# A change to a kernel

A Trainium2 kernel in Tile. Each change is traced through the code before it is run; then its result is given, and at the end why.

## The inputs

The reference program's inputs, by name, type and shape:

~~~text
L0_attn_hidden_states: float32 [8, 512, 256]
L0_attn_Wq: float32 [256, 256]
L0_attn_Wk: float32 [256, 256]
L0_attn_Wv: float32 [256, 256]
L0_attn_Wb: float32 [4, 256]
L0_attn_conv_q: float32 [256, 4]
L0_attn_conv_k: float32 [256, 4]
L0_attn_conv_v: float32 [256, 4]
L0_attn_fir_s: float32 [4, 64, 3]
L0_attn_fir_m: float32 [4, 64, 15]
L0_attn_fir_l: float32 [4, 64, 63]
L0_attn_gate_w: float32 [4, 5, 256]
L0_attn_gate_b: float32 [4, 5]
L0_attn_log_temp: float32 [4, 1]
L0_attn_eps_param: float32 [4, 1]
L0_attn_norm_w: float32 [64]
L0_attn_Wo: float32 [256, 256]
L0_ffn_weight: float32 [256, 256]
L0_ffn_aux_weight1: float32 [256, 256]
L0_ffn_aux_weight2: float32 [256, 256]
L0_ffn_bias: float32 [256]
L1_attn_Wq: float32 [256, 1024]
L1_attn_bq: float32 [1024]
L1_attn_Wkv: float32 [256, 256]
L1_attn_bkv: float32 [256]
L1_attn_Wo: float32 [1024, 256]
L1_ffn_Wr: float32 [48, 256]
L1_ffn_W1: float32 [48, 4, 256, 256]
L1_ffn_b1: float32 [48, 4, 256]
L1_ffn_W2: float32 [48, 4, 256, 64]
L1_ffn_b2: float32 [48, 4, 64]
L2_attn_Wq: float32 [256, 256]
L2_attn_Wk: float32 [256, 256]
L2_attn_Wv: float32 [256, 256]
L2_attn_Wo: float32 [256, 256]
L2_attn_q_scale: float32 [16]
L2_attn_k_scale: float32 [16]
L2_ffn_w_gate: int32 [768, 256]
L2_ffn_w_up: int32 [768, 256]
L2_ffn_w_down: int32 [256, 768]
L3_attn_W_in: float32 [1024, 256]
L3_attn_W_conv: float32 [512, 1, 4]
L3_attn_b_conv: float32 [512]
L3_attn_W_xproj: float32 [48, 512]
L3_attn_W_dt: float32 [512, 16]
L3_attn_b_dt: float32 [512]
L3_attn_A_log: float32 [512, 16]
L3_attn_D: float32 [512]
L3_attn_W_out: float32 [256, 512]
L3_ffn_w_router: float32 [256, 8]
L3_ffn_w1: float32 [8, 256, 512]
L3_ffn_w3: float32 [8, 256, 512]
L3_ffn_w2: float32 [8, 512, 256]
L3_ffn_ws1: float32 [256, 512]
L3_ffn_ws3: float32 [256, 512]
L3_ffn_ws2: float32 [512, 256]
~~~

## The kernel

This version passes the check below. Parts that the changes do not touch are left out, as marked.

~~~python
import math
from contextlib import ExitStack, contextmanager
from itertools import chain
import concourse.bass as bass
import concourse.tile as tile
from concourse import mybir
from concourse._compat import with_exitstack
F32 = mybir.dt.float32
I32 = mybir.dt.int32
U32 = mybir.dt.uint32
U8 = mybir.dt.uint8
AF = mybir.ActivationFunctionType
# ... lines 13 to 16 left out
P = 128
NB = 8
L = 512
NT = 4
# ... lines 21 to 33 left out
class Kern:
    def __init__(self, ctx, tc, i):
# ... lines 36 to 38 left out
        self.xpool = ctx.enter_context(tc.tile_pool(name="xres", bufs=1))
        self.wpool = ctx.enter_context(tc.tile_pool(name="wts", bufs=1))
        self.small = ctx.enter_context(tc.tile_pool(name="small", bufs=3))
        self.dram = ctx.enter_context(tc.tile_pool(name="dram", bufs=1, space=DRAM))
        self.C = self.const.tile([P, 384], F32, name="C")
        nc.sync.dma_start(out=self.C, in_=i["consts"][:, 0:384])
        self.ident = self.C[:, C_ID:C_ID + 128]
# ... lines 46 to 49 left out
        self.XA = self.xpool.tile([P, NB, NT, D], F32, name="X")
        self.X = [self.XA[:, b] for b in range(NB)]
# ... lines 52 to 72 left out
        for _ in range(3):
# ... lines 74 to 77 left out
    def stats(self, tiles, tag):
# ... lines 79 to 81 left out
        for n, t in enumerate(tiles):
# ... lines 83 to 109 left out
    def norm_T(self, b, pool, psum, ptag, xn=None, dst=None):
# ... lines 111 to 114 left out
        for k in range(2):
            ps = psum.tile([P, L], F32, tag=ptag, name=f"pxT{b}_{k}")
            for n in range(NT):
                nc.tensor.transpose(
                    ps[:, n * P:(n + 1) * P], xn[:, n, k * P:(k + 1) * P], self.ident)
# ... lines 120 to 132 left out
    def add_norm(self, b, ys, pool, tag="yn", halves=(), parts=1):
# ... lines 134 to 138 left out
        for n, ps in enumerate(halves):
# ... lines 140 to 149 left out
    def project_out(self, b, chunks, psum, ptag, pool, tag="yn", leave=False, parts=1):
        nc = self.nc
        ys, halves = [], []
        for half in range(2):
            ps = psum.tile([P, 2, D], F32, tag=ptag, name=f"py{b}_{half}")
            for j in range(2):
                n = 2 * half + j
                for c, (lhsT, rhs) in enumerate(chunks):
# ... lines 158 to 160 left out
                ys.append(ps[:, j, :])
            halves.append(ps)
# ... lines 163 to 175 left out
    K.nc.sync.dma_start(out=w[0:1, 1536:1792], in_=K.i["l0f_b"])
# ... lines 177 to 181 left out
    K.nc.sync.dma_start(out=w[:, 2560:3072], in_=K.i["l1_pe"])
    K.nc.sync.dma_start(out=w[:, 3072:3081], in_=K.i["l1_b"])
    K.nc.sync.dma_start(out=w[0:1, 3088:3216], in_=K.i["l1_bv"])
# ... lines 185 to 189 left out
    K.nc.sync.dma_start(out=w[:, 96:480], in_=K.i["l1f_b1"])
# ... lines 191 to 195 left out
    K.nc.sync.dma_start(out=w[:, 1536:1568], in_=K.i["l2_row"].partition_broadcast(P))
# ... lines 197 to 212 left out
    K.nc.sync.dma_start(out=w[0:16, 3456:3968], in_=K.i["l3_wdt"])
# ... lines 214 to 218 left out
    K.nc.sync.dma_start(out=w[:, 16:24], in_=K.i["consts"][:, C_IOTA:C_IOTA + 8])
def l0_attn(K):
    nc, tc = K.nc, K.tc
    w = K.W["l0_attn"]
    W = w[:, 0:2 * A_END].rearrange("p (k n) -> p k n", k=2)
    row = w[:, 2304:2332]
    H, J, G = 4, 8, 32
    HALF = NB // 2
    with ExitStack() as es:
# ... lines 228 to 233 left out
        fd = dram("fd", G, 3 * 192 * 8)
# ... lines 235 to 237 left out
        q_d, k_d, v_d = (dram(c, NB * P, 1024) for c in "qkv")
        g_d = dram("g", NB * 32, 64)
        pq_d = dram("pq", NB * H, L)
        t_d, tt_d = dram("t", NB * 32, 4096), dram("tt", NB * 32, 4096)
        f_d = dram("f", NB * J, D * 64)
        def window(t, offset, *ap):
            a = t[0:1, 0:1]
            return bass.AP(tensor=a.tensor, offset=a.offset + offset, ap=[list(x) for x in ap])
        wo = w[:, 2400:2912].rearrange("p (k n) -> p k n", k=2)
        for k in range(2):
            nc.vector.tensor_scalar(
                wo[:, k, :], W[:, k, A_O:A_O + D], W[:, k, A_NW:A_NW + 1], None, ALU.mult)
        lg = w[:, 2912:2976].rearrange("p (k n) -> p k n", k=2)
        nc.vector.memset(lg[:, :, 24:32], 0.0)
        nc.vector.tensor_copy(lg[:, :, 0:24], W[:, :, A_BG:A_BG + 24])
        sel = w[:, 2976:3104].rearrange("p (c n) -> p c n", c=4)
        nc.vector.memset(sel, 0.0)
        for r in range(2):
            half = slice(64 * r, 64 * r + 64)
            for c in range(4):
                nc.vector.memset(sel[half, c, 24 + 2 * c + r:25 + 2 * c + r], 1.0)
        itemp = cst.tile([P, H], F32, name="itemp")
        nc.scalar.activation(itemp, row[:, 20:24], AF.Exp, scale=-1.0)
        epsc = cst.tile([P, H], F32, name="epsc")
        nc.vector.tensor_scalar(epsc, row[:, 24:28], 0.0, 0.2, ALU.max, ALU.min)
        c1 = cst.tile([P, H], F32, name="c1")
        nc.vector.tensor_scalar(c1, epsc, -5.0, 1.0, ALU.mult, ALU.add)
        SSK = cst.tile([P, NB, NT, H], F32, name="SSK")
        def inverse(g):
            flat = K.XA[:, HALF * g:HALF * g + HALF].rearrange("p b n d -> p (b n d)")
            T = flat.rearrange("p (i j) -> p i j", i=64)
            nc.sync.dma_start(out=flat, in_=s_d[g * P:(g + 1) * P, :])
            gb = pin.tile([P, 64], F32, tag="gb", name=f"gb{g}")
            nc.sync.dma_start(
                out=gb, in_=window(g_d, g * P * 64, (64, P), (1, 64)))
            gn = pin.tile([P, 64], F32, tag="gn", name=f"gn{g}")
            nc.vector.tensor_scalar(gn, gb, -1.0, None, ALU.mult)
            yield
            def blocks(t, at, *ap):
                return bass.AP(tensor=t.tensor, offset=t.offset + at,
                               ap=[list(t.ap[0])] + [list(x) for x in ap])
            both = blocks(flat, 0, (2080, 2), (64, 32), (1, 32))
            nc.vector.tensor_tensor(
                both, both, blocks(gn, 0, (32, 2), (1, 32), (0, 32)), ALU.mult)
            yield
            for j in range(1, 31):
                r = 31 - j
                tmp = pin.tile([P, 512], F32, tag="tmp", name=f"tmp{g}_{j}")
                tmp = tmp[:, 0:2 * r * j].rearrange("p (q a b) -> p q a b", q=2, a=r)
                low = blocks(flat, 64 * (j + 1), (2080, 2), (64, r), (1, j))
                nc.vector.tensor_tensor(
                    tmp, blocks(flat, 64 * (j + 1) + j, (2080, 2), (64, r), (0, j)),
                    blocks(flat, 64 * j, (2080, 2), (0, r), (1, j)), ALU.mult)
                nc.vector.tensor_tensor(low, low, tmp, ALU.add)
                if j % 2:
                    yield
            nc.vector.tensor_tensor(
                both, both, blocks(gb, 0, (32, 2), (0, 32), (1, 32)), ALU.mult)
            yield True
            nc.gpsimd.affine_select(
# ... lines 298 to 303 stand in the diff
                nc.scalar.copy(tt, T[:, :, 16 * q:16 * q + 16].rearrange("p i j -> p j i"))
                nc.scalar.dma_start(
                    out=tt_d[g * P:(g + 1) * P, 1024 * q:1024 * q + 1024],
                    in_=tt.rearrange("p i j -> p (i j)"))
                yield
        @contextmanager
        def behind():
            with ExitStack() as stack:
                traced = nc.cur_bb.bb.instructions
                for e in (mybir.EngineType.SP, mybir.EngineType.DVE,
                          mybir.EngineType.Activation, mybir.EngineType.Pool):
                    stack.enter_context(tc.issue_after(
                        next(x for x in reversed(traced) if x.engine == e)))
                yield
        def strengths(g, p):
            rw = p.tile([32, 2, 4, 64], F32, tag="rws", name=f"rws{g}")
            for m, at in enumerate((0, 28)):
# ... lines 321 to 326 stand in the diff
            den = rw[:, 1].rearrange("p h t -> p (h t)")
# ... lines 328 to 333 stand in the diff
                    in_=bt[J * b:J * b + J, :])
        TTs = [K.XA[:, 2 * i:2 * i + 2].rearrange("p b n d -> p (b n d)").rearrange(
            "p (n h t) -> p n h t", n=NT, h=H) for i in range(2)]
        def load_tt(b):
            TT = TTs[b if b < 2 else 2 + b % 3]
            if b < 2:
                nc.gpsimd.memset(TT[64:128, :, :, 0:64], 0.0)
            nc.gpsimd.memset(TT[0:64, :, :, 64:128], 0.0)
            for r in range(2):
                half = slice(64 * r, 64 * r + 64)
                nc.sync.dma_start(
                    out=TT[half, :, :, half].rearrange("p n h t -> p (n h) t"),
                    in_=window(tt_d, (b * 32 + r * 16) * 4096,
                               (64, 64), (4096, NT * H), (1, 64)))
# ... lines 348 to 353 stand in the diff
                prw = pool(ef, "pr", 2, space=PSUM)
                zero = p1.tile([32, 1024], F32, tag="S", name="zero")
                nc.gpsimd.memset(zero, 0.0)
                pf = pmm.tile([81, D], F32, tag="mm", name="pfd")
                for c in range(2):
                    nc.tensor.transpose(pf[:, c * P:(c + 1) * P], W[:, c, A_FS:A_FL + 63], K.ident)
                taps_T = p1.tile([81, D], F32, tag="rw", name="taps_T")
                nc.scalar.copy(taps_T, pf)
                for f, (col, taps) in enumerate(((A_FS, 3), (A_FM, 15), (A_FL, 63))):
                    at = 1536 * f + 8 * (P - taps)
                    nc.sync.dma_start(
                        out=window(fd, 1536 * f, (4608, G), (1, 8 * (P - taps))),
                        in_=zero[:, 0:8 * (P - taps)])
                    nc.sync.dma_start(
                        out=window(fd, 1536 * f + 1024, (4608, G), (1, 512)), in_=zero[:, 0:512])
                    nc.sync.dma_start(
                        out=window(fd, at, (8, taps), (4608, G), (1, 8)),
                        in_=taps_T[col - A_FS:col - A_FS + taps].rearrange("u (g c) -> u g c", c=8))
                def front(b):
                    xT = K.norm_T(b, p1, pmm, "mm", dst=p2.tile([P, 2, L], F32, tag="xT", name=f"xT{b}"))
                    pr = prw.tile([32, L], F32, tag="rw", name=f"prw{b}")
                    for k in range(2):
                        nc.tensor.matmul(
                            pr, lhsT=lg[:, k, :], rhs=xT[:, k, :], start=(k == 0), stop=False)
                    qT = p3.tile([P, 2, L], F32, tag="qk", name=f"qT{b}")
                    kT = p3.tile([P, 2, L], F32, tag="qk", name=f"kT{b}")
                    vT = p1.tile([P, 2, 64 + L], F32, tag="vT", name=f"vT{b}")
                    nc.gpsimd.memset(vT[:, :, 0:64], 0.0)
                    for j, (col, dst) in enumerate(
                            ((A_K, kT), (A_Q, qT), (A_V, vT[:, :, 64:64 + L]))):
                        for c in range(2):
                            ps = pmm.tile([P, L], F32, tag="mm", name=f"pj{b}_{j}_{c}")
                            for k in range(2):
                                nc.tensor.matmul(
                                    ps, lhsT=W[:, k, col + c * P:col + (c + 1) * P],
                                    rhs=xT[:, k, :], start=(k == 0), stop=(k == 1))
                            cc = A_CV + 4 * (1, 0, 2)[j]
                            cw = W[:, c, cc:cc + 4]
                            acc = p2.tile([P, L], F32, tag="cacc", name=f"ca{b}_{j}_{c}")
                            nc.scalar.mul(acc, ps, cw[:, 3:4])
                            for s in range(1, 4):
                                nc.vector.scalar_tensor_tensor(
                                    acc[:, s:], ps[:, :L - s], cw[:, 3 - s:4 - s], acc[:, s:],
                                    ALU.mult, ALU.add)
                            nc.scalar.activation(dst[:, c, :], acc, AF.Silu)
                            yield
                            if j < 2:
                                sq = p2.tile([P, L], F32, tag="sq", name=f"sq{b}_{j}_{c}")
                                nc.scalar.activation(sq, dst[:, c, :], AF.Square)
                                nc.tensor.matmul(
                                    pr, lhsT=sel[:, 2 * (1 - j) + c, :], rhs=sq, start=False,
                                    stop=(j == 1 and c == 1))
                    rw = p1.tile([32, L], F32, tag="rw", name=f"rw{b}")
                    nc.scalar.copy(rw, pr)
                    nc.sync.dma_start(
                        out=window(rows_d, b * J * 2048, (64, 32), (2048, J), (1, 64)),
                        in_=rw.rearrange("r (j t) -> r j t", j=J))
                    nc.sync.dma_start(out=q_d[b * P:(b + 1) * P, :], in_=qT.rearrange("p c t -> p (c t)"))
                    nc.sync.dma_start(out=k_d[b * P:(b + 1) * P, :], in_=kT.rearrange("p c t -> p (c t)"))
                    pt = pmm.tile([P, NT, 32], F32, tag="mm", name=f"prt{b}")
                    for n in range(NT):
                        nc.tensor.transpose(
                            pt[:, n, :], rw[:, n * P:(n + 1) * P], K.ident[0:32, 0:32])
                    nc.vector.tensor_copy(SSK[:, b], pt[:, :, 28:32])
                    yield
                    for j in range(0, J, 2):
                        ps = pmm.tile([P, 2, D], F32, tag="mm", name=f"pvw{b}_{j}")
                        for m in range(2):
                            for c in range(2):
                                at = 64 * (j + m)
                                nc.tensor.transpose(
                                    ps[:, m, c * P:(c + 1) * P], vT[:, c, at:at + P], K.ident)
                        nc.scalar.copy(Vw[:, b, j:j + 2, :], ps)
                        yield
                    S = p1.tile([P, NT, H, P], F32, tag="S", name=f"S{b}")
                    for n in range(0, NT, 2):
                        pss = [pmm.tile([P, 2, 2, P], F32, tag="mm", name=f"pkk{b}_{n}_{r}")
                               for r in range(2)]
                        for m in range(2):
                            for c in range(2):
                                for r in range(2):
                                    kh = kT[64 * r:64 * r + 64, c, (n + m) * P:(n + m + 1) * P]
                                    nc.tensor.matmul(
                                        pss[r][:, m, c, :], lhsT=kh, rhs=kh, start=True, stop=True)
                        for r in range(2):
                            nc.scalar.copy(S[:, n:n + 2, r::2, :], pss[r])
                    for r in range(2):
                        half = slice(64 * r, 64 * r + 64)
                        nc.sync.dma_start(
                            out=window(s_d, (b * 32 + r * 16) * 4096,
                                       (64, 64), (4096, NT * H), (1, 64)),
                            in_=S[half, :, :, half].rearrange("p n h t -> p (n h) t"))
                    nc.sync.dma_start(
                        out=s10_d[b * 64:(b + 1) * 64, :].rearrange("p (n h t) -> p n h t", n=NT, h=H),
                        in_=S[64:128, :, :, 0:64])
# ... lines 449 to 492 stand in the diff
                        gz[:, h], gz[:, h],
                        row[:, 5 * h:5 * h + 5, None].to_broadcast([P, 5, 64]), ALU.add)
                    nc.vector.tensor_scalar(gz[:, h], gz[:, h], itemp[:, h:h + 1], None, ALU.mult)
                    nc.vector.tensor_reduce(
                        gm[:, h, :], gz[:, h].rearrange("p f t -> p t f"), AX.X, ALU.max)
                    nc.vector.tensor_tensor(
                        gz[:, h], gz[:, h], gm[:, h, None, :].to_broadcast([P, 5, 64]),
                        ALU.subtract)
                    nc.scalar.activation(gz[:, h], gz[:, h], AF.Exp)
                    nc.vector.tensor_reduce(
                        gm[:, h, :], gz[:, h].rearrange("p f t -> p t f"), AX.X, ALU.add)
                    nc.vector.reciprocal(gm[:, h, :], gm[:, h, :])
                    nc.vector.tensor_scalar(gm[:, h, :], gm[:, h, :], c1[:, h:h + 1], None, ALU.mult)
                    nc.vector.tensor_tensor(
                        gz[:, h], gz[:, h], gm[:, h, None, :].to_broadcast([P, 5, 64]), ALU.mult)
                    nc.vector.tensor_scalar(
                        gt[:, h, 0:3, :], gz[:, h, 0:3, :], epsc[:, h:h + 1], None, ALU.add)
                    nc.vector.tensor_scalar(
                        gt[:, h, 3, :], gz[:, h, 4, :], epsc[:, h:h + 1], None, ALU.add)
                def query_scales():
                    nc.vector.tensor_scalar(
                        ssq, rw_all[:, 20:24, :].rearrange("p h t -> p (h t)"), 1e-6, None, ALU.add)
                    rq = K.rsqrt(ssq, 256, "rq", p1)
                    rq = rq.rearrange("p (h t) -> p h t", h=H)
                    for h in range(H):
                        nc.vector.scalar_tensor_tensor(
                            rq[:, h, :], gz[:, h, 3, :], epsc[:, h:h + 1], rq[:, h, :],
                            ALU.add, ALU.mult)
                    for b in range(NB):
                        nc.sync.dma_start(
                            out=window(pq_d, b * H * L, (64, J), (L, H), (1, 64)),
                            in_=rq[J * b:J * b + J])
                def value_scales():
                    sk = SSK.rearrange("p b n h -> p (b n h)")
# ... lines 527 to 539 stand in the diff
                    for half in range(2):
                        ps = pmm.tile([P, 2, 4, 64], F32, tag="fir", name=f"pf{g}_{half}")
                        for m in range(2):
                            for r in range(2):
                                c = 4 * r + 2 * half + m
# ... lines 545 to 557 stand in the diff
                    nc.gpsimd.tensor_tensor(s2, s1[:, :, 0, :], s1[:, :, 1, :], ALU.add)
                    for r in range(2):
# ... lines 560 to 587 stand in the diff
        pmm = pool(es, "pm2", 3, space=PSUM)
        pst = pool(es, "pst", 2, space=PSUM)
        pseq = pool(es, "ps", 3, space=PSUM)
        for i in range(3):
            t = p1.tile([P, NT, H, P], F32, name=f"TT{i}")
            nc.gpsimd.memset(t[64:128, :, :, 0:64], 0.0)
            TTs.append(t)
        Us = []
        ones2 = p1.tile([P, P], F32, name="ones2")
        nc.gpsimd.memset(ones2, 0.0)
        for r in range(2):
            half = slice(64 * r, 64 * r + 64)
            nc.gpsimd.memset(ones2[half, half], -0.5 / 64)
        T1s = [p1.tile([P, NT, H, 32], F32, name=f"T1{i}") for i in range(2)]
        W21s = [p1.tile([P, NT, H, 32], F32, name=f"W21{i}") for i in range(2)]
        for i in range(2):
            t = p1.tile([P, 2, H, 64], F32, name=f"U{i}")
            nc.gpsimd.memset(t, 0.0)
            Us.append(t)
        states = []
        for i in range(4):
            t = p1.tile([P, 2, P], F32, name=f"state{i}")
            nc.gpsimd.memset(t, 0.0)
            states.append(t)
        def loads(b):
            TT = TTs[b if b < 2 else 2 + b % 3]
            TS = p2.tile([P, NT, H, 64], F32, tag="TS", name=f"TS{b}")
            if b > 1:
                load_tt(b)
            nc.sync.dma_start(
                out=T1s[b % 2][64:96].rearrange("p n h t -> p (n h) t"),
                in_=window(t_d, (b * 32 + 16) * 4096, (64, 32), (4096, NT * H), (1, 32)))
            nc.sync.dma_start(
                out=TS[0:64].rearrange("p n h t -> p (n h) t"),
                in_=window(t_d, b * 32 * 4096, (64, 64), (4096, NT * H), (1, 64)))
            nc.sync.dma_start(
                out=TS[64:128].rearrange("p n h t -> p (n h t)"), in_=s10_d[b * 64:(b + 1) * 64, :])
            qT = p2.tile([P, 2, L], F32, tag="qT", name=f"bq{b}", bufs=3)
            kT = p2.tile([P, 2, L], F32, tag="kT", name=f"bk{b}", bufs=3)
            PQ = p1.tile([P, 2, L], F32, tag="PQ", name=f"PQ{b}")
            V = p2.tile([P, NT, D], F32, tag="V", name=f"bv{b}")
            F = p2.tile([P, 2, L], F32, tag="F", name=f"bf{b}")
            nc.sync.dma_start(out=kT.rearrange("p c t -> p (c t)"), in_=k_d[b * P:(b + 1) * P, :])
            nc.sync.dma_start(out=qT.rearrange("p c t -> p (c t)"), in_=q_d[b * P:(b + 1) * P, :])
            for r in range(2):
                nc.sync.dma_start(
                    out=PQ[64 * r:64 * r + 64],
                    in_=window(pq_d, (b * H + r) * L, (0, 64), (2 * L, 2), (1, L)))
            nc.sync.dma_start(out=V.rearrange("p n d -> p (n d)"), in_=v_d[b * P:(b + 1) * P, :])
            for c in range(2):
                nc.sync.dma_start(
                    out=F[:, c, :].rearrange("p (j t) -> p j t", j=J),
                    in_=window(f_d, b * J * D * 64 + c * P * 64, (64, P), (D * 64, J), (1, 64)))
            nc.gpsimd.tensor_tensor(qT, qT, PQ, ALU.mult)
            return TT, TS, qT, kT, V, F
        def back(b, TT, TS, qT, kT, V, F):
            T1, W21 = T1s[b % 2], W21s[b % 2]
# ... lines 645 to 669 left out
            nc.scalar.mul(TS[two[0], :, :, 0:32], px[two[0]], -1.0)
            nc.vector.tensor_scalar(TT[one[0], :, :, two[0]], px[one[0]], -1.0, None, ALU.mult)
            nc.scalar.mul(TT[one[1], :, :, two[1]], px[one[1]], -1.0)
            yield
            for m in range(2):
# ... lines 675 to 690 left out
                nc.scalar.mul(TT[0:64, ns, :, 64:128], ps, -1.0)
                yield
            oT = p1.tile([P, 2, L], F32, tag="oT", name=f"oT{b}", bufs=2)
            sq = p1.tile([P, 2, L], F32, tag="sq", name=f"sq{b}", bufs=2)
            S = None
            for n in range(NT):
                u_ = f"{b}_{n}"
                tok = slice(n * P, (n + 1) * P)
                if n % 2 == 0:
                    att = p2.tile([P, 2, H, P], F32, tag="at", name="at" + u_)
# ... lines 701 to 710 left out
                    for r in range(2):
                        nc.vector.tensor_tensor(
                            att[:, :, r::2, :], pss[r],
                            K.up[:, None, None, :].to_broadcast([P, 2, 2, P]), ALU.mult)
                at = att[:, n % 2]
                if n < NT - 1:
                    pk = pmm.tile([P, D], F32, tag="mm", name="pk" + u_)
                    for c in range(2):
                        nc.tensor.transpose(pk[:, c * P:(c + 1) * P], kT[:, c, tok], K.ident)
                    kt = p2.tile([P, D], F32, tag="kt", name="kt" + u_)
                    nc.scalar.copy(kt, pk)
                R = V[:, n]
                if n > 0:
# ... lines 724 to 728 left out
                    R = p2.tile([P, D], F32, tag="R", name="R" + u_)
# ... lines 730 to 736 left out
                u = p2.tile([P, D], F32, tag="u", name="u" + u_)
# ... lines 738 to 768 left out
            ro = p1.tile([P, 2, L], F32, tag="ro", name=f"ro{b}")
# ... lines 770 to 785 left out
            K.project_out(b, [(oT[:, c, :], wo[:, c, :]) for c in range(2)], pmm, "mm", p1)
        K.log_exp_tables()
        K.log_exp = True
        ahead = {b: loads(b) for b in range(2)}
        live, begun, steps = [back(0, *ahead[0])], 1, 0
        while live:
            for x in list(live):
                if next(x, x) is x:
                    live.remove(x)
            steps += 1
            if begun == 2 and steps % 2:
                with behind():
                    next(inv, None)
            if begun < NB and steps >= 16:
                live.append(back(begun, *ahead[begun]))
                begun, steps = begun + 1, 0
                assert begun < HALF or next(inv, 0) == 0
                if begun < NB:
                    ahead[begun] = loads(begun)
        K.log_exp = False
def l0_ffn(K):
    nc, tc = K.nc, K.tc
    w = K.W["l0_ffn"]
    W = w[:, 0:1536].rearrange("p (k n) -> p k n", k=2)
# ... lines 810 to 826 left out
                ps = ps4.tile([P, 2, D], F32, tag="py", name=f"py{b}_{half}")
# ... lines 828 to 837 left out
def l1_attn(K):
    nc, tc = K.nc, K.tc
    w = K.W["l1_attn"]
    W = w[:, 0:2560].rearrange("p (k n) -> p k n", k=2)
    pe, bq, bv = w[:, 2560:3072], w[:, 3072:3081], w[0:1, 3088:3216]
    H = 8
    ch = K.choice = Choice(K)
    ch.counters()
    with ExitStack() as es:
# ... lines 847 to 861 left out
        def front(b):
            xT = K.norm_T(b, s1, pmm, "mm")
            yield
            QT[b] = sb.tile([P, H, L], F32, tag="QT", name=f"QT{b}")
            kT[b] = sb.tile([P, L], F32, tag="kT", name=f"kT{b}")
            for h in (H, *range(H)):
                ps = pmm.tile([P, L], F32, tag="mm", name=f"pq{b}_{h}")
                for k in range(2):
                    nc.tensor.matmul(
                        ps, lhsT=W[:, k, h * P:(h + 1) * P], rhs=xT[:, k, :],
                        start=(k == 0), stop=(k == 1))
                dst = QT[b][:, h, :] if h < H else kT[b]
                nc.vector.scalar_tensor_tensor(dst, ps, bq[:, h:h + 1], pe, ALU.add, ALU.add)
                if h == H:
                    nc.gpsimd.tensor_scalar(dst, dst, 1.0 / math.sqrt(128), None, ALU.mult)
                yield
            V[b] = sb.tile([P, NT, P], F32, tag="V", name=f"V{b}")
            ps = pmm.tile([P, NT, P], F32, tag="mm", name=f"pv{b}")
            for n in range(NT):
                nc.tensor.matmul(ps[:, n, :], lhsT=K.ones, rhs=bv, start=True, stop=False)
                for k in range(2):
                    nc.tensor.matmul(
                        ps[:, n, :], lhsT=xT[:, k, n * P:(n + 1) * P],
                        rhs=W[:, k, 1152:1280], start=False, stop=(k == 1))
            nc.scalar.copy(V[b], ps)
# ... lines 887 to 901 left out
        def turn(b, h, qt, p, PT):
            pt = pT.tile([P, NT, P], F32, tag="t", name=f"t{b}_{h}_{qt}")
            for kt in range(qt + 1):
                nc.tensor.transpose(pt[:, kt, :], p[:, kt * P:(kt + 1) * P], K.ident)
# ... lines 906 to 932 left out
        for _ in front(0):
            pass
        for b in range(NB):
            for h in range(H):
# ... lines 937 to 940 left out
                if h == 3 and b + 1 < NB:
                    nxt = front(b + 1)
                for qt in range(NT):
                    late.append((b, h, qt, scores(b, h, qt)))
                    if len(late) > 2:
                        behind(*late.pop(0))
                    if qt % 2:
                        next(nxt, None)
                    for _ in range((RATE[b] + 3 - qt) // 4):
                        next(sort, None)
            for _ in nxt:
                pass
        for t in late:
            behind(*t)
        for _ in sort:
            pass
class Choice:
    E, NL, K = 48, 10, 128
    GROUPS = ((0, 1), (2, 3), (4, 5), (6,), (7,))
    def __init__(self, K):
# ... lines 961 to 972 left out
        nc.scalar.dma_start(
            out=self.out_d.rearrange("(n p) d -> p n d", p=P),
            in_=zero[:, None, :].to_broadcast([P, NB * NT, D]))
# ... lines 976 to 980 left out
        for g, seqs in enumerate(self.GROUPS):
# ... lines 982 to 984 left out
        G = len(self.GROUPS)
        self.VV = cst.tile([P, G, k], F32, name="VV")
        self.TAB = cst.tile([P, G, k, 2], F32, name="TAB")
# ... lines 988 to 990 left out
        K, nc = self.kern, self.kern.nc
# ... lines 992 to 1009 left out
    def lists(self, g):
# ... lines 1011 to 1037 left out
        for j, x in enumerate((self.VV[0:E, g, :], odd)):
            last = g == len(self.GROUPS) - 1 and j == 1
            yield from self.merge(x, f"{g}_{j}", last)
    def merge(self, x, uid, last):
# ... lines 1042 to 1048 left out
        while s and not last:
            u = self.sb.tile([E, k], F32, tag="mg", name=f"mg{uid}_{s}")
            a, b = (v.rearrange("p (m h s) -> p m h s", h=2, s=s) for v in (t, u))
            for h, op in enumerate((ALU.min, ALU.max)):
# ... lines 1053 to 1059 left out
    def slots(self, cst, sb, psum, ptag):
        K, nc = self.kern, self.kern.nc
        E, NL, k, G = self.E, self.NL, self.K, len(self.GROUPS)
# ... lines 1063 to 1067 left out
        cnt = cst.tile([P, 2, G], F32, name="cnt")
        for j, op in enumerate((ALU.is_gt, ALU.is_ge)):
            t = cst.tile([P, G, k], F32, name=f"cmp{j}")
# ... lines 1071 to 1074 left out
        both = cst.tile([E, 2, G, 2], F32, name="both")
        nc.vector.tensor_copy(both[:, :, :, 0], cnt[0:E])
        nc.vector.tensor_copy(both[:, :, :, 1], cnt[up])
        gt, ge = (both[:, j].rearrange("p g h -> p (g h)") for j in range(2))
        eq = cst.tile([E, NL], F32, name="eq")
        nc.vector.tensor_tensor(eq, ge, gt, ALU.subtract)
# ... lines 1081 to 1085 left out
        nc.vector.tensor_tensor_scan(end[:, 1:], one, gt, 0.0, ALU.mult, ALU.add)
# ... lines 1087 to 1091 left out
        fe = cst.tile([P, G, 2], F32, name="fe")
# ... lines 1093 to 1095 left out
        at = cst.tile([P, G], F32, name="at")
        nc.vector.tensor_tensor(at, self.start, fe[:, :, 0], ALU.subtract)
        ati = cst.tile([P, G], U32, name="ati")
# ... lines 1099 to 1102 left out
        for g in range(G):
# ... lines 1104 to 1107 left out
            win.append(t)
# ... lines 1109 to 1114 left out
        own = [cst.tile([P, G, k], F32, name=f"own{j}") for j in range(2)]
        for j, op in enumerate((ALU.is_ge, ALU.is_lt)):
            nc.vector.tensor_tensor(
                own[j], self.slot[:, None, :].to_broadcast([P, G, k]),
                fe[:, :, j:j + 1].to_broadcast([P, G, k]), op)
        nc.vector.tensor_tensor(own[0], own[0], own[1], ALU.mult)
        pgot = [psum.tile([P, E], F32, tag=ptag, name=f"pgot{j}") for j in range(2)]
        for j in (1, 0):
            for g, t in enumerate(win):
# ... lines 1124 to 1130 left out
                nc.tensor.matmul(
                    pgot[j], lhsT=v, rhs=self.sel, start=(g == 0), stop=(g == G - 1))
# ... lines 1133 to 1137 left out
    def counters(self):
        K, nc, cst, E, k = self.kern, self.kern.nc, self.cst, self.E, self.K
        G = len(self.GROUPS)
        self.slot = cst.tile([P, k], F32, name="slot")
        self.start = cst.tile([P, G], F32, name="start")
        for t, n, step, m in ((self.slot, k, 1, 0), (self.start, G, k, G * k)):
# ... lines 1144 to 1147 left out
        nc.gpsimd.tensor_tensor(self.sel, K.ident[:, 0:E], K.ident[:, 64:64 + E], ALU.add)
def l1_ffn(K):
# ... lines 1150 to 1153 left out
    with ExitStack() as es:
# ... lines 1155 to 1164 left out
        for _ in ch.lists(len(ch.GROUPS) - 1):
            pass
        wT, iT = ch.slots(cst, sb, pmm, "mm")
        for e in range(E):
# ... lines 1169 to 1179 left out
            for c in range(2):
                nc.tensor.transpose(ps[:, c, :], xg[:, c * P:(c + 1) * P], K.ident)
# ... lines 1182 to 1214 left out
    K.late = late
def l2_attn(K):
    nc, tc = K.nc, K.tc
    w = K.W["l2_attn"]
    W = w[:, 0:1536].rearrange("p (k n) -> p k n", k=2)
    row = w[:, 1536:1568]
    wo = w[:, 2048:2560].rearrange("p (k n) -> p k n", k=2)
    with ExitStack() as es:
# ... lines 1223 to 1241 left out
        def padding(j):
            for t in (qkp, va, mx):
# ... lines 1244 to 1247 left out
                nc.scalar.activation(
                    t[j].rearrange(f"p {names} -> p ({names})"),
                    K.ident[:, 0:1].to_broadcast([P, n]), AF.Identity, scale=0.0)
# ... lines 1251 to 1273 left out
        def moments(tiles, tag):
# ... lines 1275 to 1277 left out
            for n, t in enumerate(tiles):
# ... lines 1279 to 1296 left out
        def front(b, res):
# ... lines 1298 to 1337 left out
            nc.vector.tensor_tensor(
                f, f, half_row[:, None, :].to_broadcast([P, NT, 32]), ALU.mult)
            yield
            for n in range(NT):
                nc.gpsimd.tensor_tensor(
                    QKP[:, n, :, 0:16], QKP[:, n, :, 0:16],
                    f[:, n, :, None].to_broadcast([P, 32, 16]), ALU.mult)
# ... lines 1345 to 1348 left out
            for n in range(NT):
                pv = pmm.tile([P, D], F32, tag="mm", name=f"pv{b}_{n}")
                for k in range(2):
                    nc.tensor.matmul(
                        pv, lhsT=xT[:, k, n * P:(n + 1) * P], rhs=W[:, k, 512:768],
                        start=(k == 0), stop=(k == 1))
                res["v"] = twice_silu(VA[:, n, :, 0:16], pv, 16, f"v{b}_{n}")
                yield
        def turned(src, g, uid):
            ps = pmm.tile([P, L], F32, tag="mm", name="pt" + uid)
            for n in range(NT):
                nc.tensor.transpose(
                    ps[:, n * P:(n + 1) * P],
                    src[:, n, 4 * g:4 * g + 4].rearrange("p h d -> p (h d)"), K.ident)
# ... lines 1363 to 1368 left out
        def keys(i):
# ... lines 1370 to 1374 left out
            for m in range(2):
                nc.gpsimd.tensor_tensor(
                    KZs[i][:, m, :], KT, own[:, m:m + 1].to_broadcast([P, L]), ALU.mult)
        def maxima(i, qt, js):
# ... lines 1379 to 1382 left out
            for j in js:
# ... lines 1384 to 1388 left out
                tiles.append(ps)
# ... lines 1390 to 1399 left out
        def weights(i, kt, js):
# ... lines 1401 to 1407 left out
            for j in js:
# ... lines 1409 to 1413 left out
                tiles.append(ps)
# ... lines 1415 to 1436 left out
        def spread(b, g, OS, O):
            ps = pmm.tile([P, NT * 4, 32], F32, tag="mm", name=f"pot{b}_{g}")
            for n in range(NT):
                nc.tensor.transpose(
                    ps[:, 4 * n:4 * n + 4, :].rearrange("p h d -> p (h d)"),
                    OS[:, n * P:(n + 1) * P], K.ident)
# ... lines 1443 to 1445 left out
            for n in range(NT):
                nc.vector.tensor_tensor(
                    o4[:, n, 4 * g:4 * g + 4, :], ps[:, 4 * n:4 * n + 4, 0:16],
                    rs[:, 4 * n:4 * n + 4, :].to_broadcast([P, 4, 16]), ALU.mult)
        def finish(b, O):
            OT = s1.tile([P, 2, L], F32, tag="OT", name=f"OT{b}")
            for k in range(2):
                ps = pmm.tile([P, L], F32, tag="mm", name=f"pOT{b}_{k}")
                for n in range(NT):
                    nc.tensor.transpose(
                        ps[:, n * P:(n + 1) * P], O[:, n, k * P:(k + 1) * P], K.ident)
# ... lines 1457 to 1471 left out
        fronts = [front(b, res[b]) for b in range(NB)]
# ... lines 1473 to 1491 left out
        def among(s, half):
            b, at = s // 16, (s % 16, half)
            with ExitStack() as stack:
                held(stack)
                if b + 1 < NB:
                    for _ in range(NEXT.get(at, 0)):
                        next(fronts[b + 1], None)
                if b and at in LAST:
                    next(ends[b - 1], None)
        padding(0)
        for _ in fronts[0]:
            pass
# ... lines 1504 to 1537 left out
        for _ in ends[NB - 1]:
            pass
def l3_attn(K):
# ... lines 1541 to 1543 left out
    W = w[:, 2048:2048 + 4 * M_END].rearrange("p (k n) -> p k n", k=4)
    wdt = w[0:16, 3456:3968]
    NS, STEPS = 16, 32
    with ExitStack() as es:
# ... lines 1548 to 1572 left out
        for c in range(4):
            for s in range(5):
                col = M_D if s == 4 else M_CV + 3 - s
                nc.vector.tensor_scalar(
                    dg[:, c, s, :], K.ident, W[:, c, col:col + 1], None, ALU.mult)
# ... lines 1578 to 1584 left out
        def moments(tiles, tag):
# ... lines 1586 to 1589 left out
            for n, x in enumerate(tiles):
# ... lines 1591 to 1615 left out
        def turn_x(b, key="xT"):
# ... lines 1617 to 1619 left out
            for k in range(2):
                ps = pmm.tile([P, L], F32, tag="mm", name=f"p{key}{b}_{k}")
                for n in range(NT):
                    nc.tensor.transpose(
                        ps[:, n * P:(n + 1) * P], xn[:, n, k * P:(k + 1) * P], K.ident)
                out.append((R[b][key][:, k, :], ps))
# ... lines 1626 to 1733 left out
        def gate(b, h):
            for m, y in enumerate(R[b].pop(("y", h))):
# ... lines 1736 to 1738 left out
        def turn_g(b, h):
# ... lines 1740 to 1742 left out
            for c in range(2):
                ps = pmm.tile([P, L], F32, tag="mm", name=f"pg{b}_{h}_{c}")
                for n in range(NT):
                    nc.tensor.transpose(
                        ps[:, n * P:(n + 1) * P], t[:, n, c * P:(c + 1) * P], K.ident)
                out.append((R[b]["g", h][:, c, :], ps))
# ... lines 1749 to 1776 left out
        def spread(k):
            if k < len(order):
# ... lines 1779 to 1786 left out
                on.tensor_tensor(
                    dBs[k], R[b]["du", h], B[:, None, :].to_broadcast([P, 2, L]), ALU.mult)
# ... lines 1789 to 1803 left out
        def weigh(k):
            nc.gpsimd.tensor_tensor(
                hs[k], hs[k], row_C.pop(k)[:, None, :].to_broadcast([P, 2, L]), ALU.mult)
# ... lines 1807 to 1810 left out
        def summed(k):
            b, h, n = order[k]
            t = hs.pop(k)
            for q in range(NT):
                for c in range(2):
                    nc.tensor.matmul(
                        R[b]["y", h][q // 2][:, q % 2, c * P:(c + 1) * P],
                        lhsT=t[:, c, q * P:(q + 1) * P], rhs=K.ident, is_transpose=True,
# ... lines 1819 to 1821 left out
        def in_order(last):
            traced, prev = nc.cur_bb.bb.instructions, {}
            start = next(k for k in reversed(range(len(traced))) if traced[k] is last) + 1
# ... lines 1825 to 1838 left out
        def pieces(b, p):
# ... lines 1840 to 1860 left out
            if b == 0:
                for p0, p1 in ((1, 6), (2, 7), (3, 8), (4, 9), (5, 10)):
                    ffn[p1] = ffn.pop(p0)
# ... lines 1864 to 1870 left out
            if p == 22 and b < NB:
                todo.append((burst, b))
# ... lines 1873 to 1917 left out
        for k in range(len(order) + 17):
# ... lines 1919 to 1928 left out
            elif p == 24 and len(now) > 1:
                now.append(now.pop(0))
# ... lines 1931 to 1946 left out
def l3_ffn(K):
# ... lines 1948 to 1958 left out
    with ExitStack() as es:
# ... lines 1960 to 1969 left out
        def load_weights(src, uid, sel, dst=None):
            ts = []
            for n, (nm, s, k) in enumerate(zip(("w1", "w3", "w2"), src, (2, 2, 4))):
# ... lines 1973 to 1977 left out
                ts.append(t)
            return ts
        def experts(xT, n, ws, pool, uid):
# ... lines 1981 to 1983 left out
            for c in range(0, 4, m):
                pg = []
                for ww in (w1, w3):
# ... lines 1987 to 1992 left out
                    pg.append(ps)
# ... lines 1994 to 1997 left out
        def down(hT, ts, w2, uid):
            ps = pY.tile([P, len(ts), D], F32, tag="y", name=f"y{uid}")
            for j, n in enumerate(ts):
# ... lines 2001 to 2011 left out
        def route(b, sb):
# ... lines 2013 to 2025 left out
            nc.vector.tensor_tensor(g, pl, m[:, :, None].to_broadcast([P, NT, E]), ALU.subtract)
# ... lines 2027 to 2029 left out
            nc.vector.tensor_tensor(g, g, m[:, :, None].to_broadcast([P, NT, E]), ALU.mult)
# ... lines 2031 to 2037 left out
            for j in range(2):
                nc.vector.tensor_scalar(
                    WT[:, j, b * NT:(b + 1) * NT], v8[:, :, j], 2.0 / 3.0, None, ALU.mult)
                nc.vector.tensor_tensor(
                    O[j][:, :, b * NT:(b + 1) * NT].rearrange("p e n -> p n e"),
                    iota[:, None, :].to_broadcast([P, NT, E]),
                    f8[:, :, j:j + 1].to_broadcast([P, NT, E]), ALU.is_equal)
        def places(cst):
            def tile(name, *shape, dtype=F32):
                return cst.tile([P, *shape], dtype, name=name)
# ... lines 2048 to 2059 left out
            for j, t in enumerate((K.up, ones)):
# ... lines 2061 to 2092 left out
            def wide(v):
                return v[:, :, None].to_broadcast([P, E, TT])
# ... lines 2095 to 2115 left out
            for j, (at, n) in enumerate(((0, NBIG), (NBIG, NSMALL))):
                nc.vector.tensor_tensor(
                    ge[:, at:at + n], jf[:, 0:n, None].to_broadcast([P, n, E - 1]),
                    end[:, j, None, 0:E - 1].to_broadcast([P, n, E - 1]), ALU.is_ge)
# ... lines 2120 to 2122 left out
        def table(cst, sb, hi, lo):
# ... lines 2124 to 2135 left out
            for j in range(2):
                for c in range(0, TT, S):
                    A = sb.tile([P, S, P], F32, tag="oa", name=f"oa{j}_{c}")
                    nc.vector.tensor_tensor(
                        A, at[:, None, :].to_broadcast([P, S, P]),
                        lo[:, j, c:c + S, None].to_broadcast([P, S, P]), ALU.is_equal)
                    B = sb.tile([P, S, NH], F32, tag="ob", name=f"ob{j}_{c}")
                    nc.vector.tensor_tensor(
                        B, at[:, None, 0:NH].to_broadcast([P, S, NH]),
                        hi[:, j, c:c + S, None].to_broadcast([P, S, NH]), ALU.is_equal)
                    V = sb.tile([P, S, 2, NH], F32, tag="ov", name=f"ov{j}_{c}")
                    nc.vector.tensor_tensor(
                        V, B[:, :, None, :].to_broadcast([P, S, 2, NH]),
                        val[:, j, c:c + S, :, None].to_broadcast([P, S, 2, NH]), ALU.mult)
# ... lines 2150 to 2177 left out
        def block(j, his, sb):
# ... lines 2179 to 2185 left out
            for n, h in enumerate(his):
# ... lines 2187 to 2190 left out
                for k in range(2):
                    nc.tensor.transpose(
                        ps[:, k, n * P:(n + 1) * P], xb[:, k * P:(k + 1) * P], K.ident)
# ... lines 2194 to 2197 left out
            for n, h in enumerate(his):
# ... lines 2199 to 2206 left out
                given.append(sc)
        spare = K.wslot("spare_attn")[:, 0:3072].rearrange("p (w n) -> p w n", w=3)
        ws = load_weights([i["l3f_s1"], i["l3f_s3"], i["l3f_s2"]], "sh", lambda s: s, spare)
        with ExitStack() as front:
            sb = pool("f", 2, front)
            fc = pool("g", 1, front)
# ... lines 2213 to 2239 left out
def kernel_body(ctx: ExitStack, tc: tile.TileContext, i: dict, out: bass.AP,
                         layers=LAYERS):
    K = Kern(ctx, tc, i)
    layers[0][1](K)
    K.load_x(i["x"])
    for n, (_, _, run) in enumerate(layers):
# ... lines 2246 to 2320 left out
~~~

## The check

Each version is built for the chip and then run in the instruction-level simulator with its race detector on. The run must end, and the outputs must be finite and agree with the reference within bounds. A version can fail by a data race, a semaphore race, a deadlock, NaN or inf, wrong values, a read of memory that it has not written, or a refusal by the build. The simulator fills memory that was never written with NaN and refuses most reads of bytes that still belong to an earlier tile. Tile gives a tile its slot at its first write; tiles of one tag take their slots in the order in which the code first writes them, while other ready work may be reordered; a deadlock over slots is found when the kernel is built. The race detector takes semaphore waits and drains, with what follows from them, as order. Queue order serves between TensorE's matmuls and transposes, except in the row-tile case below; on another engine it does not order a compute instruction's write after an earlier compute instruction's read, whatever the distance. It also counts as data races, when nothing orders them, two engines on one PSUM bank and 32-partition quadrant, reads included; two matmuls from different row tiles of one tiling mode into one bank and quadrant; and two Pool instructions in which different Q7 cores both read or both write the same 16 partitions, the cores being counted from each operand's start partition. A wait on an engine's compute instruction covers its earlier compute instructions. Most reads of SBUF or PSUM bytes last written under another tensor's name are refused, padding included.

## Change 1, to the kernel above

~~~diff
--- before.py
+++ after.py
@@ -298,6 +298,7 @@
                 out=T, in_=T, compare_op=ALU.is_gt, fill=0.0, base=0,
                 pattern=[[1, 64], [-1, 64]], channel_multiplier=0)
             nc.gpsimd.tensor_copy(flat[:, 0:4096:65], gb)
+            yield
             nc.sync.dma_start(out=t_d[g * P:(g + 1) * P, :], in_=flat)
             for q in range(4):
                 tt = pin.tile([P, 16, 64], F32, tag="tt", name=f"tt{g}_{q}", bufs=2)
@@ -321,6 +322,7 @@
                 nc.sync.dma_start(
                     out=rw[:, m].rearrange("p h t -> p (h t)"),
                     in_=rows_d[32 * g:32 * g + 32, at * 64:at * 64 + 256])
+            yield
             bt = p.tile([32, 256], F32, tag="bts", name=f"bts{g}")
             nc.scalar.activation(bt, rw[:, 0].rearrange("p h t -> p (h t)"), AF.Tanh, scale=0.5)
             nc.vector.tensor_scalar(bt, bt, 0.5, 0.5, ALU.mult, ALU.add)
@@ -328,6 +330,7 @@
             nc.vector.tensor_scalar(den, den, 1e-6, None, ALU.add)
             nc.vector.reciprocal(den, den)
             nc.vector.tensor_tensor(bt, bt, den, ALU.mult)
+            yield
             for b in range(HALF):
                 nc.sync.dma_start(
                     out=window(g_d, (HALF * g + b) * 2048, (256, NT), (1024, 2), (1, 256)),
@@ -348,6 +351,24 @@
         with ExitStack() as e1:
             pv = pool(e1, "v", 1)
             Vw = pv.tile([P, NB, J, D], F32, name="Vw")
+            rw_all = pv.tile([P, 24, 64], F32, name="rw_all")
+            gt = pv.tile([P, H, 4, 64], F32, name="gt")
+            gm = pv.tile([P, 256], F32, name="wgm").rearrange("p (h t) -> p h t", h=H)
+            bands = [K.XA[:, HALF + 2 * i:HALF + 2 * i + 2].rearrange(
+                "p b n d -> p (b n d)").rearrange("p (f t c) -> p f t c", f=4, c=8)
+                for i in range(2)]
+            def clear(t):
+                nc.gpsimd.memset(t[:, 0:3], 0.0)
+                nc.vector.tensor_copy(
+                    t[:, 3], K.ident[:, 64:128, None][:, ::-1, :].to_broadcast([P, 64, 8]))
+            def load_band(g):
+                t = bands[g if g < 2 else 2 + g % 3]
+                nc.sync.dma_start(
+                    out=t[:, 2].rearrange("p t c -> p (t c)"),
+                    in_=window(fd, (3 * g + 2) * 1536, (8, P), (1, 512)))
+                nc.sync.dma_start(
+                    out=t[48:128, 0:2].rearrange("p f t c -> p f (t c)"),
+                    in_=window(fd, 3 * g * 1536 + 384, (8, 80), (1536, 2), (1, 512)))
             with ExitStack() as ef:
                 p1, p2, p3 = pool(ef, "a", 1), pool(ef, "b", 2), pool(ef, "d", 3)
                 pmm = pool(ef, "pm", 6, space=PSUM)
@@ -449,44 +470,32 @@
                 inv = iter(())
                 inverted = True
                 for b in range(NB):
-                    for _ in front(b):
+                    for n, _ in enumerate(front(b)):
                         inverted = inverted or next(inv)
+                        if b == NB - 1 and n == 2:
+                            for g in range(2):
+                                clear(bands[g])
+                                load_band(g)
                     if b == HALF - 1:
-                        strengths(0, p1)
+                        for _ in strengths(0, p1):
+                            pass
                         inv = inverse(0)
                         inverted = next(inv)
                 assert inverted
             with ExitStack() as ef:
                 p1, p2 = pool(ef, "fa", 1), pool(ef, "fb", 2)
                 pmm = pool(ef, "pf", 6, space=PSUM)
-                NB_T = 3
                 s1s = p1.tile([P, 4, 2, 64], F32, name="s1")
-                gt = p1.tile([P, H, 4, 64], F32, name="gt")
-                gm = p1.tile([P, 256], F32, name="wgm").rearrange("p (h t) -> p h t", h=H)
                 ssq = p1.tile([P, 256], F32, name="wssq")
-                rw_all = p1.tile([P, 24, 64], F32, name="rw_all")
                 for r in range(2):
                     nc.sync.dma_start(
                         out=rw_all[64 * r:64 * r + 64].rearrange("p r t -> p (r t)"),
                         in_=rows_d[:, 256:28 * 64])
-                toep = []
-                for i in range(NB_T):
-                    t = p1.tile([P, 4, 64, 8], F32, name=f"toep{i}")
-                    nc.gpsimd.memset(t, 0.0)
-                    nc.vector.tensor_copy(
-                        t[:, 3],
-                        K.ident[:, 64:128, None][:, ::-1, :].to_broadcast([P, 64, 8]))
-                    toep.append(t)
-                def load_toep(g):
-                    t = toep[g % NB_T]
-                    nc.sync.dma_start(
-                        out=t[:, 2].rearrange("p t c -> p (t c)"),
-                        in_=window(fd, (3 * g + 2) * 1536, (8, P), (1, 512)))
-                    nc.sync.dma_start(
-                        out=t[48:128, 0:2].rearrange("p f t c -> p f (t c)"),
-                        in_=window(fd, 3 * g * 1536 + 384, (8, 80), (1536, 2), (1, 512)))
-                for g in range(NB_T):
-                    load_toep(g)
+                for i in range(3):
+                    bands.append(p1.tile([P, 4, 64, 8], F32, name=f"band{i}"))
+                    clear(bands[2 + i])
+                for g in range(2, 5):
+                    load_band(g)
                 gz = rw_all[:, 0:20, :].rearrange("p (h f) t -> p h f t", h=H)
                 def gates(h):
                     nc.vector.tensor_tensor(
@@ -527,13 +536,17 @@
                     nc.vector.tensor_scalar(sk, sk, 1e-6, None, ALU.add)
                     rk = K.rsqrt(sk, NB * NT * H, "rk", p1)
                     nc.vector.tensor_tensor(sk, sk, rk, ALU.mult)
-                def scaled_v(b):
-                    vs = p2.tile([P, NT, H, 64], F32, tag="vs", name=f"vs{b}")
-                    nc.vector.tensor_tensor(
-                        vs, Vw[:, b, 1::2, :].rearrange("p n (h d) -> p n h d", h=H),
-                        SSK[:, b, :, :, None].to_broadcast([P, NT, H, 64]), ALU.mult)
-                    nc.scalar.dma_start(
-                        out=v_d[b * P:(b + 1) * P, :], in_=vs.rearrange("p n h d -> p (n h d)"))
+                def scaled_v(b, n):
+                    if n == 0:
+                        vss[b] = p2.tile([P, NT, H, 64], F32, tag="vs", name=f"vs{b}")
+                    vs = vss[b]
+                    for h in range(H):
+                        nc.scalar.mul(
+                            vs[:, n, h, :], Vw[:, b, 2 * n + 1, 64 * h:64 * h + 64],
+                            SSK[:, b, n, h:h + 1])
+                    if n == NT - 1:
+                        nc.scalar.dma_start(
+                            out=v_d[b * P:(b + 1) * P, :], in_=vs.rearrange("p n h d -> p (n h d)"))
                 def filters(g):
                     h = g // 8
                     pr = p2.tile([P, 4, 4, 64], F32, tag="pr", name=f"pr{g}")
@@ -545,13 +558,13 @@
                                 nc.tensor.matmul(
                                     ps[64 * r:64 * r + 64, m],
                                     lhsT=Vw[:, :, :, 8 * g + c].rearrange("p b j -> p (b j)"),
-                                    rhs=toep[g % NB_T][:, :, :, c],
+                                    rhs=bands[g if g < 2 else 2 + g % 3][:, :, :, c],
                                     start=True, stop=True)
                         nc.vector.tensor_tensor(
                             pr[:, 2 * half:2 * half + 2], ps[:, :, :, ::-1],
                             gt[:, h, None].to_broadcast([P, 2, 4, 64]), ALU.mult)
-                    if g + NB_T < G:
-                        load_toep(g + NB_T)
+                    if 2 <= g < G - 3:
+                        load_band(g + 3)
                     s1 = s1s
                     nc.gpsimd.tensor_tensor(s1, pr[:, :, 0:2, :], pr[:, :, 2:4, :], ALU.add)
                     s2 = p2.tile([P, 4, 64], F32, tag="s2", name=f"s2_{g}")
@@ -560,28 +573,29 @@
                         nc.scalar.dma_start(
                             out=f_d[:, (8 * g + 4 * r) * 64:(8 * g + 4 * r + 4) * 64],
                             in_=s2[64 * r:64 * r + 64].rearrange("p c t -> p (c t)"))
+                vss = {}
                 gates(0)
+                value_scales()
                 for g in range(G):
                     filters(g)
                     with behind():
                         if g % 8 == 4 and g < 24:
                             gates(g // 8 + 1)
-                        if g == 2:
-                            value_scales()
                         if g == 22:
                             query_scales()
-                        if g % 4 == 3:
-                            scaled_v(g // 4)
-                        if g == 1:
-                            for _ in inv:
-                                pass
+                        scaled_v(g // NT, g % NT)
+                        if 1 <= g < 7:
+                            next(inv, None)
+                        if g == 7:
+                            assert next(inv, 0) == 0
                             for b in range(2):
                                 load_tt(b)
-                        if g == 4:
-                            strengths(1, p1)
-                        if g == 6:
+                            inv, inverted = strengths(1, p1), True
+                        if 7 <= g < 10:
+                            next(inv, None)
+                        if g == 9:
                             inv, inverted = inverse(1), False
-                        if g >= 6:
+                        if g > 9:
                             inverted = inverted or next(inv)
                 assert inverted
         p1, p2 = pool(es, "ba", 1), pool(es, "bb", 2)
~~~

### Trace

1. Hunks in order.
- Hunk 1: `inverse` gets a `yield` between the Pool `tensor_copy` and the `t_d` DMA.
- Hunks 2 and 3: `strengths` gets two `yield`s and so becomes a generator (tags `rws`, `bts`; DRAM `rows_d`, `g_d`).
- Hunk 4: `rw_all`, `gt` and `gm` move to pool `pv`. `bands[0:2]` are views of `K.XA[:, 4:8]`. `clear` and `load_band` are new.
- Hunk 5: during `front(7)`, at n == 2, bands 0 and 1 are cleared and loaded. `strengths(0, p1)` is iterated. `toep` goes, and three `band{i}` tiles come.
- Hunk 6: `scaled_v(b, n)` runs on ScalarE, in pieces, into `vss[b]` (tag `vs`).
- Hunk 7: `filters` indexes `bands`, and the reload condition changes.
- Hunk 8: `value_scales()` moves ahead of the loop, and the schedule of `inv`, `load_tt`, `strengths(1)` and `inverse(1)` changes.

2. Yields of `inverse`: one after `gn`, one after the `both` multiply, 15 for odd j in 1..29, then `yield True`. That makes `True` the 18th value. After it come the new yield and four in the q loop, so five more, and the 6th call exhausts the generator.

3. Does `inverse(0)` reach `True` in the front phase? The first `next` comes after front(3). Each front yields 6 + 1 + 4 = 11 times, so fronts 4 to 7 offer 44 steps and 17 are needed. `inverted` then stays true and the generator is suspended at `True`. The first `assert inverted` holds.

4. The tail of `inverse(0)` in the filter loop: `if 1 <= g < 7: next(inv, None)` makes six calls. g=1 runs the select and the copy, g=2 the `t_d` DMA and q=0, g=3 to 5 run q=1 to 3, and g=6 exhausts. At g=7 `assert next(inv, 0) == 0` sees 0. Had one yield remained, `None == 0` would fail, but none does. `load_tt(0)` and `load_tt(1)` therefore follow all `tt_d` writes and all reads of XA[:, 0:4] in the trace.

5. `strengths(1, p1)` has two yields: g=7 issues the row loads, g=8 forms `bt`, and g=9 issues the `g_d` DMAs and ends. Only after that does `inv` become `inverse(1)` at g=9. Its body starts at g=10, so its `gb` load is traced after the `g_d` writes. Every caller of the new generator does iterate it: the front phase has `for _ in strengths(0, p1): pass`.

6. Does `inverse(1)` reach `True` by g=31? Calls come at g=10..31, which is 22, and the 18th is at g=27. `assert inverted` holds with four calls to spare.

7. The back phase: with `begun == 2`, odd steps 1..15 give eight calls and six are needed. At begun = 4 `assert begun < HALF or next(inv, 0) == 0` sees an exhausted generator. `loads(4)`, the first to read the second group, is traced after that.

8. Are the XA views the right size, and free? Two sequences hold 2·4·256 = 2048 floats, and 4·64·8 = 2048. Band 0 covers X[4:6] and band 1 X[6:8]. At n == 2 of front(7), `norm_T(7)`, called before the first yield, is already traced, as are all earlier fronts. The rest of `front` reads only xT and its products. Tile orders the memset, copy and DMAs after those reads. `inverse(0)` still works on XA[:, 0:4]: its largest offset is 4095 in `flat`, which is disjoint from the bands.

9. Is X[4:8] needed later? The `flat` DMA of `inverse(1)` overwrote it already in the base version, during the filter loop. No printed line between front(7) and that DMA reads it as x. How the residual is obtained later lies in omitted lines, and they meet destroyed data in both versions. `inverse(1)` first writes the region at g=10, while bands 0 and 1 are last read by the matmuls of g=0 and g=1, which Tile tracks on one tensor. The name stays XA throughout, so no bytes are read under a foreign name.

10. Is every byte of a band written before a matmul reads it? `clear` zeroes `t[:, 0:3]` and fills `t[:, 3]`, together all four planes. `load_band` then overwrites plane 2 and partitions 48..127 of planes 0 and 1. For bands 0 and 1, `fd` was filled at the start of the front scope, before b=0. The clears of bands 2, 3 and 4 precede `for g in range(2, 5)`.

11. Band rotation: g=2 uses index 4, g=3 uses 2, g=4 uses 3, g=5 uses 4. The initial loads for g=2, 3 and 4 hit 4, 2 and 3. After filters(2), `load_band(5)` writes index 4, just read by g=2. In the middle, g=16 uses index 3 and loads g=19, also index 3. The last reload is at g=28, for 31, index 3. g=3 and 4 need no reload at g=0 and 1. All 32 groups are served and no FIR tap set is mixed.

12. `scaled_v(g // NT, g % NT)`: g=0 gives (0,0), g=15 gives (3,3), g=31 gives (7,3). `Vw[:, b, 2 * n + 1, 64h:64h+64]` picks the same elements as `1::2` did, and four n by four h fill the tile. The DMA leaves at n=3. Tag `vs` has two slots and vs{b+2} is first written well after vs{b}'s DMA is traced, so the slot order is sound. The per-partition scale `SSK[...h:h+1]` is [P, 1], and the passing `nc.scalar.mul(acc, ps, cw[:, 3:4])` has that operand form; the ScalarE page of the Trainium skill allows a per-partition pointer scale. `value_scales()` runs before g=0, and all SSK writes are in fronts. A cross-engine read of SSK gets Tile's semaphore.

13. `vss = {}` is bound before the first call. `gt`, `gm` and `rw_all` are still first written in the filter scope: `rw_all` by two DMAs covering 128 partitions, `gm` by the reduce. `gt` planes 0..3 come from `gates`: 0:3 and 3.

14. Does the front phase have space for 6144 + 4096 + 1024 = 11264 more bytes? Printed front tiles: Vw 65536, S 8192, rw 2048, vT 4608, rws 2048, bts 1024, xT 8192, cacc 4096, sq 4096, qk 12288, and about 4096 for a normalised x, in all 116224. With the growth that is 127488. The back phase, which passes with the same outer pools, holds p1 of about 66048 (TT 24576, ones2 512, T1/W21/U/state 16384, PQ 4096, oT and sq 16384, ro 4096) and p2 of 63488 (TS 8192, qT and kT 24576, V 8192, F 8192, at 8192, kt/R/u 6144), in all 129536, before `yn`. The new front sum is below that. Statistics tiles in omitted lines are small. The filter phase is unchanged: three bands replace three toeps.

15. Do the `behind()` edges make a cycle? They point from instructions in the block to ones traced earlier. Slots used inside (`vs`, `rws`, `bts`, `tt`, `gb`) are freed by accessors traced before the next first write. The load of `gb1` at g=10 follows the last use of `gb0` at g=1. No wait points forward.

16. Pool and PSUM neighbours: `clear`'s memset spans all 128 partitions from 0, so the cores match the other full-width Pool work. `load_tt`'s half memsets now follow filters(7), on XA bytes whose last full-width Pool writer is followed by ScalarE copies and DMAs that the memset must wait for. No PSUM tile or matmul position changes.

17. Weighing: generator counts, band rotation, coverage and space all close. The riskiest new access is the band write into X[4:8] during front(7). It is closed by `if b == NB - 1 and n == 2`, which comes after `norm_T(7)`, and by `inverse(1)` starting only at g=10. Residual doubt lies in the omitted residual path and the front's unseen tiles. The forecast is a pass.

Verdict before the run: it passes the check (chance of passing: 87 in 100).

### Result

The version passed the check. It also gave the right result on a Trainium2 chip.

## Why change 1 passed

A near version produced NaN or inf:

~~~text
NonfiniteError: l0g_105 has 8192 nan elements, 100%
~~~

From that version to this one:

~~~diff
--- before.py
+++ after.py
@@ -592,5 +592,5 @@
                                 load_tt(b)
                             inv, inverted = strengths(1, p1), True
-                        if g in (8, 9):
+                        if 7 <= g < 10:
                             next(inv, None)
                         if g == 9:
~~~

The count that could most easily break is that of `strengths(1, p1)`. Its two new `yield` lines cut it into three pieces: the `rows_d` loads, the arithmetic on `bt`, and the DMAs into `g_d`. `if 7 <= g < 10:` gives three calls. Those at g=7 and g=8 stop at the yields, and the one at g=9 issues the `g_d` writes, just before `inv, inverted = inverse(1), False` drops the generator.

The near version's `if g in (8, 9):` gave two calls, so the last piece never ran. `inverse(1)` then loaded `gb` through `window(g_d, g * P * 64, (64, P), (1, 64))`, which is 128·64 = 8192 elements, all unwritten. The message's 8192 nan elements, 100%, match that window. That `l0g_105` is `g_d` is likely from name and size, not stated.

The rule comes from the code: Python runs a generator's last piece only on the call after its last yield. Tile orders traced instructions, but cannot supply a write that was never traced. The other counts hold too: six calls drain the tail of `inverse(0)` before `assert next(inv, 0) == 0`, and `inverse(1)` reaches `yield True` at g=27.

The trace in hindsight. Step 5 decided it: it counted two yields and placed the `g_d` DMAs at g=9, before `inverse(1)` starts. One clause of step 12 is false: not all SSK writes are in fronts, since `value_scales()` rewrites SSK in place through `sk`. That does no harm, because it is traced before g=0 and Tile orders the ScalarE reads after it. 

Step 17 ranked the band write into X[4:8] as riskiest, while the near run failed at the call count of step 5.

Step 14 rests partly on a guess: "about 4096 for a normalised x" stands for left-out tiles, and its margin is 129536 − 127488 = 2048 bytes. Step 9 left the residual path open because its lines are left out. The pass, in the simulator and on the chip, settles both the space and the residual doubt for this version.

To carry over. When a helper that was called once becomes a generator driven by loop indices, count its yields plus one against the calls made before its variable is reassigned, and check that the last piece's writes are traced before their reader.
